# A change to a kernel

A Trainium2 kernel in raw Bass. Each change is traced through the code before it is run; then its result is given, and at the end why.

## The inputs

From the reference program:

~~~python
kernel_name = 'mk_adaln_d2_jaxref_r8_339e1a'
~~~

The reference program's inputs, by name, type and shape:

~~~text
L0_attn_x: float32 [2, 1024, 128]
L0_attn_W_in: float32 [512, 128]
L0_attn_conv_w: float32 [256, 4]
L0_attn_conv_b: float32 [256]
L0_attn_W_x: float32 [96, 256]
L0_attn_W_dt: float32 [256, 64]
L0_attn_b_dt: float32 [256]
L0_attn_A_log: float32 [256, 16]
L0_attn_D_param: float32 [256]
L0_attn_W_out: float32 [128, 256]
L0_ffn_router_w: float32 [8, 128]
L0_ffn_w1: float32 [8, 512, 128]
L0_ffn_b1: float32 [8, 512]
L0_ffn_w2: float32 [8, 128, 512]
L0_ffn_b2: float32 [8, 128]
L0_c: float32 [2, 128]
L0_wmod: float32 [128, 768]
L1_attn_rms_weight: float32 [128]
L1_attn_w_A: float32 [128, 128]
L1_attn_b_A: float32 [128]
L1_attn_w_x: float32 [128, 128]
L1_attn_w_sidegate: float32 [128, 128]
L1_attn_w_output: float32 [128, 128]
L1_attn_w_o: float32 [128, 128]
L1_ffn_router_w: float32 [16, 128]
L1_ffn_router_bias: float32 [16]
L1_ffn_bank_mag: float32 [16, 128, 256]
L1_ffn_bank_freq: float32 [16, 128, 256]
L1_ffn_bank_phase: float32 [16, 256]
L1_ffn_bank_down: float32 [16, 256, 128]
L1_ffn_norm_w: float32 [128]
L1_c: float32 [2, 128]
L1_wmod: float32 [128, 768]
~~~

## The kernel

This version passes the check below. Parts that the changes do not touch are left out, as marked.

~~~python
from contextlib import ExitStack
import concourse.bass as bass
from concourse import mybir
F32 = mybir.dt.float32
BF16 = mybir.dt.bfloat16
I32 = mybir.dt.int32
ALU = mybir.AluOpType
ACT = mybir.ActivationFunctionType
AX = mybir.AxisListType.X
P = 128
BATCH = 2
T = 2048
NTILE = T // P
CHUNK = 512
# ... lines 15 to 17 left out
C = 128
DIN = 256
ND = DIN // P
NS = 16
TAPS = 4
PAD = TAPS - 1
R = 64
E0, F0 = 8, 512
E1, H1 = 16, 256
FK0, FK1 = F0 // P, H1 // P
ST0 = (2 * T + E0 * (P - 1)) // P
ST0 += -ST0 % 4
ST1 = (2 * T + E1 * (P - 1)) // P
# ... lines 31 to 37 stand in the diff
LN_EPS = 1e-5
RMS_EPS1 = 1e-5
RMS_EPS2 = 1e-6
# ... lines 41 to 44 left out
TURN = 6.283185
PI = 3.141592653589793
SA, CA, GA, SB, CB, GB = range(6)
TP, C_BANK, Y_BANK = 0, 0, 6
DECAY = (1, 2, 5)
FRONT, BACK = 3, 4
XT1, PA, PX, PS, PG, BK1, XT2, SQ1 = range(8)
SCORE = (SQ1, XT1)
# ... lines 53 to 55 left out
RING = 4
# ... lines 57 to 59 left out
    at, out = 0, {}
# ... lines 61 to 64 left out
V, NVEC = columns([("conv", ND * TAPS), ("convb", ND), ("bdt", ND), ("alog", ND * NS), ("dskip", ND),
                   ("c", 2 * BATCH), ("rmsw", 1), ("ba", 1), ("rw0", E0), ("rw1", E1)])
K, NCONST = columns([("ident", P), ("tri", P), ("sel", NS), ("eiota", E1), ("jiota", ST1),
                     ("reset", E1 * NTILE)])
def adaln_two_layers(nc, x, consts, vecs, w_in, conv_rows, w_x, w_dt, w_out, w1, b1, w2, b2, wmod,
# ... lines 70 to 77 left out
    with ctx:
        start_at = 16512
        top = [start_at]
        def place(name, shape, dt=F32, at=None):
            size = 2 if dt == BF16 else 4
            for s in shape[1:]:
                size *= s
            begin = top[0] if at is None else at
            end = begin + (size + 31) // 32 * 32
            if at is None:
                top[0] = end
            assert end <= 229344, (name, end)
            return nc.alloc_sbuf_tensor_at(name, shape, dt, offset=begin), end
# ... lines 91 to 97 left out
        hT_at = top[0]
# ... lines 99 to 144 left out
        w2_s, e = place("w2_s", [P, E0, FK0, C], at=e)
# ... lines 146 to 155 left out
        freq, e = place("freq", [P, ST1, H1], at=f0_at)
# ... lines 157 to 187 left out
        assert e1 <= route_at + NRT * E1 * NTILE * 4
        dtlow, e1 = place("dtlow", [R, CHUNK], at=xcmp_at)
        assert e1 <= xcmp_at + ST1 * E1 * 4
        m_end = e
        mf_s, e = place("mf_s", [P, E1, 2 * H1], at=m_at)
        phase_s, e = place("phase_s", [P, E1, H1], at=e)
        w_end = e
        down_s, e = place("down_s", [P, E1, FK1, C], at=w_end - E1 * H1 * 4)
        assert e <= w_end
        xl0, e = place("xl0", [P, XR, C], at=w_end)
        xt0, e = place("xt0", [P, 2, P], at=e)
        hp0, e = place("hp0", [P, 2, F0], at=e)
        ht0, e = place("ht0", [P, 2, F0], at=e)
        ys0, e = place("ys0", [P, XR, C], at=e)
# ... lines 202 to 206 left out
        j_rows, e = place("j_rows", [P, 2, 2 * ST1, NTILE], BF16, at=e)
        j_hot, e = place("j_hot", [P, 2, ST1, NTILE], BF16, at=e)
        p_rep, e = place("p_rep", [P, P, NTILE], BF16, at=e)
        j_rep, e = place("j_rep", [P, ST1, NTILE], BF16, at=e)
# ... lines 211 to 215 left out
        picked, e = place("picked", [P, ST1], at=e)
        rows_f, e = place("rows_f", [P, 2, ST1], at=e)
        w4_s, e = place("w4_s", [P, 4, C], at=e)
        wo_s, e = place("wo_s", [P, C], at=e)
# ... lines 220 to 232 stand in the diff
            return ps[:, b, :] if n == 1 else ps[:, b:b + n, :]
        def chunk_of(buf, c):
            at = PAD + c % 2 * CHUNK
            return buf[:, c // 2, at:at + CHUNK]
        def decay_of(g, d):
            return bank(DECAY[(2 * g + d) % 3])
# ... lines 239 to 251 left out
        ident = cst[:, K["ident"]]
        conv_b, b_dt, d_skip = vec[:, V["convb"]], vec[:, V["bdt"]], vec[:, V["dskip"]]
        names = ("in_small in_x in_wmod in_ssm in_w1 in_l1 in_nw in_phase in_down zeros_set h_saved0 h_saved1 mod_silu mod_ps mod_done "
 "consts_b ln_stats ln_rstd h_ready hT_ps hT_sb conv_ps z_ps xc_ready zs_ready dbl_ps dtlow_sb "
 "dt_ps dt_taken softp_done dt_ready bcf_ready b_rows_saved z_raw xc_raw c_ps a_ready bu_ready scan_done prod_ready prod_pool "
 "sum_done y_ready o_ps x_added logit_ps logit_sb neg_ready pad_zeroed "
# ... lines 258 to 264 stand in the diff
        gathered = {(l, c): sem(f"gathered{l}_{c}") for l in range(2) for c in range(NCHUNK)}
        b_loaded = [sem(f"b_loaded{u}") for u in range(BRING)]
        c_loaded = [sem(f"c_loaded{u}") for u in range(CRING)]
        saved = [sem(f"rows_out{u}") for u in range(XR)]
        ROUND = (0, ST0 // XR)
        block = ctx.enter_context(nc.Block())
        @block.sync
        def _(sp):
            sp.dma_start(vec[:, :], vecs).then_inc(S["in_small"], 16)
            sp.dma_start(cst[:, :], consts).then_inc(S["in_small"], 16)
            for c in range(NCHUNK):
                sp.dma_start(x_tok[:, c * CT:(c + 1) * CT, :], x_rows[:, c * CT:(c + 1) * CT, :]).then_inc(S["in_x"], 16)
            sp.dma_start(wmod_s[:, :, :], wmod).then_inc(S["in_wmod"], 16)
            for dst, src in ((win_s[:, :], w_in), (convr_s[:, :, :], conv_rows.partition_broadcast(P)),
                             (wx_s[:, :, :], w_x), (wdt_s[:, :], w_dt), (wout_s[:, :, :], w_out)):
                sp.dma_start(dst, src).then_inc(S["in_ssm"], 16)
            later = []
            for e in range(E0):
                es = slice(e, e + 1)
                later += [(w1_s[:, es, :], w1[:, es, :], "in_w1"), (w2_s[:, es, :, :], w2[:, es, :, :], "in_w1")]
            later += [(b2_s[:, :, :], b2.partition_broadcast(P), "in_w1"), (nw_s[:, :], norm_w.partition_broadcast(P), "in_nw"),
# ... lines 286 to 291 stand in the diff
                else:
                    sp.wait_ge(S["rows1"], c + 1)
                rows = h_dram[l][1 + c * CHUNK:1 + (c + 1) * CHUNK, :].rearrange("(t p) c -> p t c", p=P)
                sp.dma_start(rows, h_tok[:, c * CT:(c + 1) * CT, :]).then_inc(S[f"h_saved{l}"], 16)
            sp.wait_ge(S["zeros_set"], 1)
            for l in range(2):
                sp.dma_start(h_dram[l][0:1, :], zero_s[0:1, :]).then_inc(S[f"h_saved{l}"], 16)
            for c in range(NCHUNK):
                sp.wait_ge(S["bcf_ready"], c + 1)
                sp.dma_start(b_rows[c], bc_f[:, c % 2, :]).then_inc(S["b_rows_saved"], 16)
                sp.wait_ge(S["b_rows_saved"], 16 * (c + 1))
                for k in range(c * NS // 2, (c + 1) * NS // 2):
                    n = 2 * k - c * NS
                    if k >= BRING:
                        sp.wait_ge(S["bu_ready"], 2 * (k - BRING + 1))
                    sp.dma_start(b_sb[:, k % BRING, :, :], b_rows[c, n:n + 2, :].partition_broadcast(P)).then_inc(b_loaded[k % BRING], 16)
                    if k >= CRING:
                        sp.wait_ge(S["prod_pool"], k - CRING + 1)
                    sp.dma_start(c_sb[:, k % CRING, :], b_rows[c, NS + n + 1, :].partition_broadcast(P)).then_inc(c_loaded[k % CRING], 16)
                    for dst, src, done in later[2 * k - 8:2 * k - 6] if k >= 4 else ():
                        sp.dma_start(dst, src).then_inc(S[done], 16)
# ... lines 313 to 316 left out
            sp.wait_ge(S["x_added"], NCHUNK)
            sp.dma_start(w4_s[:, :, :], w4).then_inc(S["in_l1"], 16)
            sp.dma_start(wo_s[:, :], wo).then_inc(S["in_l1"], 16)
            sp.dma_start(b1_s[:, :, :], b1.partition_broadcast(P)).then_inc(S["in_w1"], 16)
            sp.dma_start(mf_s[:, :, :], mf).then_inc(S["in_f1"], 16)
            sp.dma_start(phase_s[:, :, :], phase.partition_broadcast(P)).then_inc(S["in_phase"], 16)
            def load_rows(l, n, c, y):
                if c == 0:
                    for u in range(XR):
                        sp.wait_ge(saved[u], 16 * (ROUND[l] + n // XR))
                for k in range(2):
                    at = k * T + c * CHUNK
                    rows = y_dram[l][at:at + CHUNK, :].rearrange("(t p) c -> p t c", p=P)
                    sp.dma_start(y[k][:, c * CT:(c + 1) * CT, :], rows).then_inc(gathered[l, c], 16)
            for c in range(NCHUNK):
                load_rows(0, ST0, c, y0)
            for c in range(NCHUNK):
                save_rows(1, c)
            sp.wait_ge(S["up_sb1"], ST1 + GT)
            sp.dma_start(down_s[:, :, :, :], down).then_inc(S["in_down"], 16)
            for c in range(NCHUNK):
                load_rows(1, ST1, c, y1)
            for c in range(NCHUNK):
                sp.wait_ge(S["o_final"], c + 1)
                sp.dma_start(out_rows[:, c * CT:(c + 1) * CT, :], x_tok[:, c * CT:(c + 1) * CT, :]).then_inc(S["stored"], 16)
            sp.wait_ge(S["stored"], 16 * NCHUNK)
        @block.gpsimd
        def _(pool):
            chain = [0]
            def then(ins):
# ... lines 347 to 359 stand in the diff
                for k in range(2):
                    ks = slice(k * NTILE, (k + 1) * NTILE)
# ... lines 362 to 412 left out
            weigh_tiles(0, ST0)
            for j in range(XR):
                take_rows(0, j, xl0)
            for b in range(0, ST0, BATCHED):
# ... lines 417 to 423 stand in the diff
                then(nc.gpsimd.tensor_scalar(ln_rs[:, c, :], ln_mv[:, c, :, 1], LN_EPS, None, ALU.add))
                then(nc.gpsimd.tensor_tensor(ln_rs[:, c, :], ln_rs[:, c, :], eps_s[:, 3:4].broadcast_to([P, CT]), ALU.pow))
                nc.gpsimd.tensor_tensor(ln_nmr[:, c, :], ln_nmr[:, c, :], ln_rs[:, c, :], ALU.mult).then_inc(S[done], 1)
# ... lines 427 to 444 left out
            router_rows(1, 1, "t2_ps", 2, "rows1")
            router_rows(1, 2, "t2_ps", 3, "rows1")
# ... lines 447 to 455 stand in the diff
            def then(ins):
                chain[0] += 1
# ... lines 458 to 460 left out
            def rstd(s, c):
                act.wait_ge(S["ln_stats"], s * NCHUNK + c + 1)
                if s == 0:
                    then(nc.scalar.activation(ln_rs[:, c, :], ln_m2[:, c, :], ACT.Ln, bias=vec_eps(LN_EPS), scale=1.0 / C))
                else:
                    then(nc.scalar.activation(ln_rs[:, c, :], ln_mv[:, c, :, 1], ACT.Ln, bias=vec_eps(LN_EPS)))
                nc.scalar.activation(ln_rs[:, c, :], ln_rs[:, c, :], ACT.Exp, scale=-0.5).then_inc(S["ln_rstd"], 1)
# ... lines 468 to 476 left out
            def columns_first(c):
                act.wait_ge(S["hT_ps"], c + 1)
                act.wait_ge(S["pad_zeroed"], 1)
                nc.scalar.activation(chunk_of(hT, c), bank(TP), ACT.Copy).then_inc(S["hT_sb"], 1)
            def z_copy(c, d):
# ... lines 482 to 484 left out
                nc.scalar.activation(zsT[:, c % 2, d, :], bank(z_bank(c, d)), ACT.Copy).then_inc(S["z_raw"], 1)
# ... lines 486 to 518 left out
            def decays(g):
# ... lines 520 to 522 left out
                for d in range(ND):
                    if 2 * g + d >= 3:
                        act.wait_ge(S["scan_done"], 2 * g + d - 2)
                    nc.scalar.activation(decay_of(g, d), dtT[:, c % 2, d, :], ACT.Exp,
                                         scale=neg_a[:, d, n:n + 1]).then_inc(S["a_ready"], 1)
# ... lines 528 to 559 left out
            nc.scalar.activation(modT0[:, :, :], ps[:, Y_BANK, 0:BATCH * 2].rearrange("p (b k) -> p b k", k=2), ACT.Copy)
# ... lines 561 to 583 left out
            nc.scalar.activation(route[:, 8, 0:E0 * NTILE], route[:, 8, 0:E0 * NTILE], ACT.Exp).then_inc(S["pick_exp_done"], 1)
            def weigh_rows(l, st):
                for k in range(2):
                    act.wait_ge(S["j_hot_ready"], 2 * l + k + 1)
                    nc.scalar.activation(j_rows[:, k, st:2 * st, :], j_hot[:, k, 0:st, :], ACT.Copy,
                                         scale=p_next[:, 0:1]).then_inc(S["lo_ready"], 1)
# ... lines 590 to 610 stand in the diff
            nc.scalar.activation(mf_s[:, :, H1:2 * H1], mf_s[:, :, H1:2 * H1], ACT.Copy, scale=1.0 / (2 * PI)).then_inc(S["phase_done"], 1)
            nc.scalar.activation(phase_s[:, :, :], phase_s[:, :, :], ACT.Identity, bias=eps_s[:, 2:3], scale=1.0 / (2 * PI)).then_inc(S["phase_done"], 1)
            act.preload_act_table_set(LOG_EXP)
            def normed(c, rs_done, counted, done):
                act.wait_ge(S[rs_done], counted + c + 1)
                for t in range(CT):
                    ins = nc.scalar.activation(h_tok[:, c * CT + t, :], x_tok[:, c * CT + t, :], ACT.Identity,
                                               bias=ln_nmr[:, c, t:t + 1], scale=ln_rs[:, c, t:t + 1])
                ins.then_inc(S[done], 1)
            def columns_in(c):
# ... lines 621 to 623 left out
                nc.scalar.activation(chunk_of(hT, c), bank(XT1), ACT.Identity, bias=modT[:, b, 1:2], scale=modT[:, b, 0:1]).then_inc(S["hT1"], 1)
                if c:
                    act.wait_ge(S["ss_ps"], c)
                nc.scalar.activation(sq1[:, :], bank(XT1), ACT.Square, bias=modT[:, b, 1:2], scale=modT[:, b, 0:1]).then_inc(S["sq1"], 1)
            def rms_columns(c):
                act.wait_ge(S["ss_ps"], c + 1)
                then(nc.scalar.activation(xnT[:, c, :], bank(SQ1), ACT.Ln, bias=eps_s[:, 0:1]))
                nc.scalar.activation(xnT[:, c, :], xnT[:, c, :], ACT.Exp, scale=-0.5).then_inc(S["rms1"], 1)
            def sigmoids(c):
                cs = slice(c * CHUNK, (c + 1) * CHUNK)
                act.wait_ge(S["p4_ps"], 4 * c + 2)
                nc.scalar.activation(sideT[:, cs], bank(PS), ACT.Sigmoid).then_inc(S["p4_side"], 1)
                act.wait_ge(S["p4_ps"], 4 * c + 3)
                nc.scalar.activation(aT[:, cs], bank(PA), ACT.Sigmoid, bias=vec[:, V["ba"]]).then_inc(S["p4_a"], 1)
                act.wait_ge(S["p4_ps"], 4 * c + 4)
                nc.scalar.activation(gateT[:, cs], bank(PG), ACT.Sigmoid).then_inc(S["p4_gate"], 1)
            def columns_router(c):
                b = c // 2
                act.wait_ge(S["t2_ps"], c + 1)
                nc.scalar.activation(chunk_of(hT, c), bank(XT2), ACT.Identity, bias=modT[:, b, 3:4], scale=modT[:, b, 2:3]).then_inc(S["hT2"], 1)
# ... lines 644 to 671 left out
            normed_out(3)
            columns_router(3)
# ... lines 674 to 714 stand in the diff
                    ins = nc.scalar.activation(o1sq[:, t, :], o1[:, t, :], ACT.Square, scale=C ** -0.5, accum_out=ssum[:, t:t + 1])
                ins.then_inc(S["o_sq"], 1)
# ... lines 717 to 719 left out
                nc.scalar.activation(ss, ss, ACT.Exp, scale=-0.5).then_inc(S["o_rstd"], 1)
            def weigh_second(c):
                act.wait_ge(gathered[1, c], 16 * 2)
                for t in range(c * CT, (c + 1) * CT):
                    ins = nc.scalar.activation(y1[0][:, t, :], y1[0][:, t, :], ACT.Copy, scale=wts[:, 0, t:t + 1])
# ... lines 725 to 733 left out
        def _(pe):
            def transposes(c):
# ... lines 736 to 738 left out
                for t in range(CT):
                    last = nc.tensor.transpose(ps[:, TP, t * P:(t + 1) * P], h_tok[:, c * CT + t, :], ident)
                last.then_inc(S["hT_ps"], 1)
            def score_first(c):
                pe.wait_ge(S["hT_sb"], NCHUNK + c + 1)
                for t in range(CT):
                    last = nc.tensor.matmul(ps[:, BACK, t * E1:t * E1 + E0], hR[:, t * P:(t + 1) * P],
                                            vec[:, V["rw0"]], start=True, stop=True)
                last.then_inc(S["logit_ps"], 1)
            def ranks(l, e):
# ... lines 749 to 751 left out
                nc.tensor.matmul(ps[:, 2, 0:n], ones_b[:, :], mask_b[:, 0:n], start=True, stop=True).then_inc(S["rank_ps"], 1)
            def table(l, st):
                for k in range(2):
# ... lines 755 to 757 left out
                    for t in range(NTILE):
                        last = nc.tensor.matmul(ps[:, 3, 0:2 * st], p_hot[:, k, :, t], j_rows[:, k, 0:2 * st, t],
# ... lines 760 to 777 left out
            def conv(c, d):
# ... lines 779 to 783 left out
                for k in range(TAPS):
                    last = nc.tensor.matmul(bank(conv_bank(c, d)), wconv[:, k, d * P:(d + 1) * P], hT[:, b, lo + k:lo + k + CHUNK],
                                            start=k == 0, stop=k == TAPS - 1)
                last.then_inc(S["conv_ps"], 1)
            def low_rows(c):
                pe.wait_ge(S["xc_ready"], c + 1)
                for d in range(ND):
                    last = nc.tensor.matmul(ps[0:R + 2 * NS, dbl_bank(c), :], wx_s[:, d, :], xcT[:, c % 2, d, :], start=d == 0, stop=d == ND - 1)
# ... lines 792 to 806 left out
            def add_up(g):
                n = g % NS
                for d in range(ND):
                    last = nc.tensor.matmul(bank(Y_BANK + d), ident, prod[:, g % RING, d, :], start=n == 0, stop=n == NS - 1)
# ... lines 811 to 813 left out
            def project_out(c):
# ... lines 815 to 819 left out
                for t in range(CT):
                    for d in range(ND):
                        last = nc.tensor.matmul(ps[:, out_bank(c), t * P:(t + 1) * P], yT[:, d, t * P:(t + 1) * P],
                                                wout_g[:, c // 2, d, :], start=d == 0, stop=d == ND - 1)
                last.then_inc(S["o_ps"], 1)
            def rows_back(c):
# ... lines 826 to 830 left out
                for t in range(CT):
                    last = nc.tensor.transpose(ps[:, BACK, t * P:(t + 1) * P], h_tok[:, c * CT + t, :], ident)
# ... lines 833 to 848 left out
            for b in range(BATCH):
                for i, k in enumerate((CB, SB)):
                    last = nc.tensor.matmul(ps[:, Y_BANK, b * 2 + i:b * 2 + i + 1], mod[:, 0, b, k, :], ident[:, 0:1], start=True, stop=True)
# ... lines 852 to 884 left out
            ranks(0, E0)
            table(0, ST0)
            for b in range(BATCH):
                for i, k in enumerate((CA, SA, CB, SB)):
                    last = nc.tensor.matmul(ps[:, BACK, b * 4 + i:b * 4 + i + 1], mod[:, 1, b, k, :], ident[:, 0:1], start=True, stop=True)
            last.then_inc(S["modT_ps"], 1)
            def at(j):
# ... lines 892 to 900 stand in the diff
                nc.tensor.matmul(bank(2 + u), xt0[:, u, :], w1_s[:, bass.ds(e, 1), :].rearrange("p a f -> p (a f)"),
                                 start=True, stop=True).then_inc(S["up_ps0"], 1)
            def turn_h0(j, u):
                pe.wait_ge(S["up_sb0"], j + 3)
# ... lines 905 to 950 stand in the diff
            up0(n - 1, 1)
            turn_h0(n - 2, 0)
# ... lines 953 to 957 left out
            def rows_in(c):
# ... lines 959 to 961 left out
                for t in range(CT):
                    last = nc.tensor.transpose(ps[:, XT1, t * P:(t + 1) * P], h_tok[:, c * CT + t, :], ident)
                last.then_inc(S["t1_ps"], 1)
            def mean_square(c):
# ... lines 966 to 968 left out
                nc.tensor.matmul(bank(SQ1), ones_c[:, :], sq1[:, :], start=True, stop=True).then_inc(S["ss_ps"], 1)
            def project_in(c):
                pe.wait_ge(S["xn1"], c + 1)
                for m, b, free in ((1, PX, "b_gated"), (2, PS, "p4_side"), (0, PA, "p4_a"), (3, PG, "p4_gate")):
                    if c:
                        pe.wait_ge(S[free], c)
                    nc.tensor.matmul(bank(b), w4_s[:, m, :], xnT[:, c, :], start=True, stop=True).then_inc(S["p4_ps"], 1)
            def project_back(c):
# ... lines 977 to 980 left out
                for t in range(CT):
                    nc.tensor.matmul(ps[:, BK1, t * P:(t + 1) * P], gateT[:, c * CHUNK + t * P:c * CHUNK + (t + 1) * P],
                                     wo_g[:, c // 2, :], start=True, stop=False)
                    last = nc.tensor.matmul(ps[:, BK1, t * P:(t + 1) * P], h[:, t * P:(t + 1) * P], diag_g[:, c // 2, :],
                                            start=False, stop=True)
                last.then_inc(S["o1_ps"], 1)
            def rows_router(c):
# ... lines 988 to 990 left out
                for t in range(CT):
                    last = nc.tensor.transpose(ps[:, XT2, t * P:(t + 1) * P], h_tok[:, c * CT + t, :], ident)
                last.then_inc(S["t2_ps"], 1)
            def score_second(c):
# ... lines 995 to 999 left out
                for t in range(CT):
                    last = nc.tensor.matmul(ps[:, SCORE[c % 2], t * E1:(t + 1) * E1], h[:, t * P:(t + 1) * P], vec[:, V["rw1"]], start=True, stop=True)
                last.then_inc(S["logit_ps"], 1)
# ... lines 1003 to 1024 left out
            rows_router(3)
            score_second(3)
            ranks(1, E1)
# ... lines 1028 to 1069 stand in the diff
            def then(ins):
                chain[0] += 1
                ins.then_inc(S["dve_chain"], 1)
# ... lines 1073 to 1086 left out
            def modulate(c, scale, shift):
                h = h_tok[:, c * CT:(c + 1) * CT, :]
                wide = lambda k: mod[:, 0, c // 2, k, :].unsqueeze(1).broadcast_to([P, CT, C])
                then(nc.vector.tensor_tensor(h, h, wide(scale), ALU.mult))
# ... lines 1091 to 1336 left out
            dve.sem_inc(S["dn_sb0"], 2)
            def at(j):
                return slice(j, j + 1) if isinstance(j, int) else bass.ds(j, 1)
            def expert_of(l, j, n):
                return dve.value_load(tile_i[TAB:TAB + 1, l, at(j)], min_val=0, max_val=n - 1)
# ... lines 1342 to 1390 left out
            def gated_scan(c):
                cs = slice(c * CHUNK, (c + 1) * CHUNK)
                dve.wait_ge(S["p4_side"], c + 1)
                nc.vector.tensor_tensor(bT[:, cs], bank(PX), sideT[:, cs], ALU.mult).then_inc(S["b_gated"], 1)
# ... lines 1395 to 1400 left out
            def attention_in(c):
                xs = x_tok[:, c * CT:(c + 1) * CT, :]
                dve.wait_ge(S["o1_ps"], c + 1)
                nc.vector.tensor_tensor(xs, xs, bank(BK1).rearrange("p (t c) -> p t c", c=C), ALU.add).then_inc(S["x1_added"], 1)
# ... lines 1405 to 1423 left out
            scales(ST1)
            for c in range(NCHUNK):
                take_logits(1, c, E1, SCORE[c % 2])
                best_two(E1, slice(c * CT, (c + 1) * CT))
# ... lines 1428 to 1439 stand in the diff
                gs = bass.ds(g * GT, GT)
                dve.wait_ge(S["soft_l1"], g + 1)
# ... lines 1442 to 1500 stand in the diff
            def result(c):
                ss = ssum[:, c * CT:(c + 1) * CT]
# ... lines 1503 to 1569 left out
~~~

## The check

Each version is built for the chip and then run in the instruction-level simulator with its race detector on. The run must end, and the outputs must be finite and agree with the reference within bounds. A version can fail by a data race, a semaphore race, a deadlock, NaN or inf, wrong values, a read of memory that it has not written, or a refusal by the build. The simulator fills memory that was never written with NaN and refuses most reads of bytes that still belong to an earlier tile.

## Change 1, to the kernel above

~~~diff
--- before.py
+++ after.py
@@ -31,7 +31,6 @@
 ST1 += -ST1 % 4
 XR = 8
 BATCHED = 1
-AHEAD = 4
 PICKS = 2 * NTILE
 GT = 4
 NG = ST1 // GT
@@ -220,13 +219,13 @@
         wo_g, e = place("wo_g", [P, BATCH, C], at=e)
         mag, e = place("mag", [P, ST1, H1], at=w_end)
         xl1, e = place("xl1", [P, XR, C], at=h_at)
-        xt1, e = place("xt1", [P, 2, P], at=e)
+        xt1, e = place("xt1", [P, 2, 2 * P], at=e)
         assert e <= hT_at
         ys1, e = place("ys1", [P, XR, C], at=h_at)
-        hd1, e = place("hd1", [P, 2, H1], at=e)
-        ht1, e = place("ht1", [P, 2, H1], at=e)
+        ht1, e = place("ht1", [P, 2, 2 * H1], at=e)
         assert e <= hT_at
         fabs, e = place("fabs", [P, 2, GT, H1], at=hT_at)
+        hd1, e = place("hd1", [P, 2, GT, H1], at=hT_at)
         hold = route[:, 0:2 * GT, :].rearrange("p (q a) h -> p q a h", q=2)
         ps = ctx.enter_context(nc.psum_tensor("ps", [P, 8, CHUNK], F32))
         def bank(b, n=1):
@@ -258,7 +257,7 @@
  "mask_ready rank_ps pick_exp pick_exp_done tiles_ready j_hot_ready p_hot_ready hi_ready lo_ready table_ps rows_ready "
  "xt_ps0 xt_sb0 up_ps0 up_sb0 ht_ps0 ht_sb0 dn_ps0 dn_sb0 "
  "modT_ps prep_done y_scaled ln1 rs1 rms1 rs2 xhat1 t1_ps hT1 sq1 ss_ps xn1 o1_ps x1_added ln2 xhat2 t2_ps hT2 rows1 p4_ps p4_a p4_side p4_gate gated_y b_gated carried in_f1 "
- "xt_ps1 xt_sb1 up_ps1 up_abs1 up_sb1 soft_e1 soft_l1 theta1 whole1 turned1 cos1 tanh1 hid1 ht_ps1 ht_sb1 dn_ps1 dn_sb1 "
+ "xt_ps1 xt_sb1 up_ps1 up_abs1 mag_sb1 up_sb1 soft_e1 soft_l1 theta1 whole1 turned1 trig1 hid1 ht_ps1 ht_sb1 dn_ps1 dn_sb1 "
  "o_mix o_sq o_rstd o_final stored act_chain dve_chain pool_chain phase_done w_scaled").split()
         S = {n: sem(n) for n in names}
         loaded = [sem(f"rows_loaded{u}") for u in range(XR)]
@@ -286,6 +285,7 @@
                       (rb1_s[:, :], rbias1.partition_broadcast(P), "in_nw")]
             sp.sem_inc(S["xt_ps0"], 2)
             sp.sem_inc(S["xt_ps1"], 2)
+            sp.sem_inc(S["dn_sb1"], 2)
             def save_rows(l, c):
                 if l == 0:
                     sp.wait_ge(S["h_ready"], NCHUNK + c + 1)
@@ -347,13 +347,13 @@
                 chain[0] += 1
                 ins.then_inc(S["pool_chain"], 1)
                 pool.wait_ge(S["pool_chain"], chain[0])
-            def take_rows(l, j, xl, ahead=XR):
-                if j >= ahead:
-                    pool.wait_ge(S[f"xt_ps{l}"], j - ahead + 3)
+            def take_rows(l, j, xl):
+                if j >= XR:
+                    pool.wait_ge(S[f"xt_ps{l}"], j - XR + 3)
                 pool.indirect_dma_start(xl[:, j % XR, :], None, h_dram[l],
                                         bass.IndirectOffsetOnAxis(ap=rows_i[:, 0, j:j + 1], axis=0)).then_inc(loaded[j % XR], 16)
-            def put_rows(l, j, ys):
-                pool.wait_ge(S[f"dn_sb{l}"], j + 3)
+            def put_rows(l, j, ys, copied):
+                pool.wait_ge(S[f"dn_sb{l}"], copied + 3)
                 pool.indirect_dma_start(y_dram[l], bass.IndirectOffsetOnAxis(ap=rows_i[:, 1, j:j + 1], axis=0),
                                         ys[:, j % XR, :], None).then_inc(saved[j % XR], 16)
             def weigh_tiles(l, st):
@@ -417,7 +417,7 @@
                 for j in range(b + XR, min(b + XR + BATCHED, ST0)):
                     take_rows(0, j, xl0)
                 for j in range(b, b + BATCHED):
-                    put_rows(0, j, ys0)
+                    put_rows(0, j, ys0, j)
             def inverse_std(c, moments_done, done):
                 pool.wait_ge(S[moments_done], c + 1)
                 nc.gpsimd.tensor_scalar(ln_nmr[:, c, :], ln_mv[:, c, :, 0], -1.0, None, ALU.mult)
@@ -447,9 +447,9 @@
             router_rows(1, 3, "t2_ps", 4, "rows1")
             weigh_tiles(1, ST1)
             for j in range(ST1):
-                take_rows(1, j, xl1, AHEAD)
+                take_rows(1, j, xl1)
             for j in range(ST1):
-                put_rows(1, j, ys1)
+                put_rows(1, j, ys1, j // 2)
         @block.scalar
         def _(act):
             chain = [0]
@@ -590,21 +590,21 @@
             weigh_rows(0, ST0)
             act.sem_inc(S["xt_sb0"], 2)
             act.sem_inc(S["ht_sb0"], 2)
-            def copy_xt(l, xt, j, u):
-                act.wait_ge(S[f"xt_ps{l}"], j + 3)
-                nc.scalar.activation(xt[:, u, :], ps[:, u, 0:P], ACT.Copy).then_inc(S[f"xt_sb{l}"], 1)
+            def copy_xt(j, u):
+                act.wait_ge(S["xt_ps0"], j + 3)
+                nc.scalar.activation(xt0[:, u, :], ps[:, u, 0:P], ACT.Copy).then_inc(S["xt_sb0"], 1)
             def relu_ht(j, u):
                 act.wait_ge(S["ht_ps0"], j + 3)
                 nc.scalar.activation(ht0[:, u, :], bank(4 + u), ACT.Relu).then_inc(S["ht_sb0"], 1)
-            copy_xt(0, xt0, 0, 0)
-            copy_xt(0, xt0, 1, 1)
+            copy_xt(0, 0)
+            copy_xt(1, 1)
             with act.Fori(0, (ST0 - 4) // 4) as i:
                 for k in range(4):
-                    copy_xt(0, xt0, i * 4 + (k + 2), k % 2)
+                    copy_xt(i * 4 + (k + 2), k % 2)
                     relu_ht(i * 4 + k, k % 2)
             for j in range(ST0 - 4, ST0):
                 if j + 2 < ST0:
-                    copy_xt(0, xt0, j + 2, j % 2)
+                    copy_xt(j + 2, j % 2)
                 relu_ht(j, j % 2)
             act.wait_ge(S["in_f1"], 16)
             act.wait_ge(S["in_phase"], 16)
@@ -674,41 +674,56 @@
             act.wait_ge(S["pick_exp"], 2)
             nc.scalar.activation(route[:, 8, 0:NTILE], route[:, 8, 0:NTILE], ACT.Exp).then_inc(S["pick_exp_done"], 1)
             weigh_rows(1, ST1)
-            act.sem_inc(S["xt_sb1"], 2)
             act.sem_inc(S["theta1"], 2)
-            copy_xt(1, xt1, 0, 0)
+            act.sem_inc(S["mag_sb1"], 2)
+            def copy_xt1(p, u):
+                act.wait_ge(S["xt_ps1"], p * 2 + 4)
+                nc.scalar.activation(xt1[:, u, :], ps[:, u, 0:2 * P], ACT.Copy).then_inc(S["xt_sb1"], 1)
+            def freq_abs(p, u, q):
+                act.wait_ge(S["up_ps1"], p * 2 + 2)
+                nc.scalar.activation(fabs[:, q, 2 * u:2 * u + 2, :], ps[:, 2 + 2 * u:4 + 2 * u, H1:2 * H1], ACT.Abs).then_inc(S["up_abs1"], 1)
+            def mag_copy(p, u):
+                nc.scalar.activation(mag[:, bass.ds(p * 2, 2), :], ps[:, 2 + 2 * u:4 + 2 * u, 0:H1], ACT.Copy).then_inc(S["mag_sb1"], 1)
             def soft_exp(g, q):
-                act.wait_ge(S["up_abs1"], g * GT + GT)
+                act.wait_ge(S["up_abs1"], g * 2 + 2)
                 nc.scalar.activation(fabs[:, q, :, :], fabs[:, q, :, :], ACT.Exp, scale=-2 * PI).then_inc(S["soft_e1"], 1)
             def soft_log(g, q):
                 act.wait_ge(S["soft_e1"], g + 1)
                 nc.scalar.activation(fabs[:, q, :, :], fabs[:, q, :, :], ACT.Ln, bias=1.0).then_inc(S["soft_l1"], 1)
-            def group_abs(g, q, last=False, g1=None):
+            def up_group(g, q, g1=None, last=False):
                 act.wait_ge(S["theta1"], g + 1)
-                for k in range(GT):
-                    j = g * GT + k
-                    if not (last and k == GT - 1):
-                        copy_xt(1, xt1, j + 1, (k + 1) % 2)
-                    act.wait_ge(S["up_ps1"], j + 3)
-                    nc.scalar.activation(fabs[:, q, k, :], ps[:, 2 + k, H1:2 * H1], ACT.Abs).then_inc(S["up_abs1"], 1)
-                    if g1 is not None:
-                        if k == 0:
-                            soft_exp(g1, 1 - q)
-                        if k == 1:
-                            soft_log(g1, 1 - q)
-            group_abs(0, 0)
+                freq_abs(g * 2, 0, q)
+                if not last:
+                    copy_xt1(g * 2 + 2, 0)
+                mag_copy(g * 2, 0)
+                if g1 is not None:
+                    soft_exp(g1, 1 - q)
+                freq_abs(g * 2 + 1, 1, q)
+                if not last:
+                    copy_xt1(g * 2 + 3, 1)
+                if g1 is not None:
+                    soft_log(g1, 1 - q)
+                mag_copy(g * 2 + 1, 1)
+            copy_xt1(0, 0)
+            copy_xt1(1, 1)
+            up_group(0, 0)
             with act.Fori(0, NG // 2 - 1) as i:
                 for q in range(2):
-                    group_abs(i * 2 + (q + 1), 1 - q, g1=i * 2 + q)
-            group_abs(NG - 1, 1, last=True, g1=NG - 2)
+                    up_group(i * 2 + (q + 1), 1 - q, g1=i * 2 + q)
+            up_group(NG - 1, 1, g1=NG - 2, last=True)
             soft_exp(NG - 1, 1)
             soft_log(NG - 1, 1)
+            def trig(g):
+                gs = bass.ds(g * GT, GT)
+                nc.scalar.activation(mag[:, gs, :], mag[:, gs, :], ACT.Tanh)
+                nc.scalar.activation(freq[:, gs, :], freq[:, gs, :], ACT.Sin, scale=-TURN).then_inc(S["trig1"], 1)
             act.preload_act_table_set(SILU_TANH_SIN)
+            act.wait_ge(S["mag_sb1"], 2 + 2 * NG)
+            act.wait_ge(S["turned1"], NG - 1)
+            with act.Fori(0, NG - 1) as g:
+                trig(g)
             act.wait_ge(S["turned1"], NG)
-            with act.Fori(0, NG) as g:
-                gs = bass.ds(g * GT, GT)
-                nc.scalar.activation(mag[:, gs, :], mag[:, gs, :], ACT.Tanh).then_inc(S["tanh1"], 1)
-                nc.scalar.activation(freq[:, gs, :], freq[:, gs, :], ACT.Sin, scale=-TURN).then_inc(S["cos1"], 1)
+            trig(NG - 1)
             def squares(c):
                 act.wait_ge(S["o_mix"], c + 1)
                 for t in range(c * CT, (c + 1) * CT):
@@ -892,9 +907,9 @@
                 return slice(j, j + 1) if isinstance(j, int) else bass.ds(j, 1)
             def expert_of(l, j, n):
                 return pe.value_load(tile_i[TAB:TAB + 1, l, at(j)], min_val=0, max_val=n - 1)
-            def turn_x(l, xl, j, j2, u):
-                pe.wait_ge(loaded[u], j2 * 16 + 16 * (ROUND[l] + 1))
-                nc.tensor.transpose(ps[:, u % 2, 0:P], xl[:, u, :], ident).then_inc(S[f"xt_ps{l}"], 1)
+            def turn_x(j, j2, u):
+                pe.wait_ge(loaded[u], j2 * 16 + 16)
+                nc.tensor.transpose(ps[:, u % 2, 0:P], xl0[:, u, :], ident).then_inc(S["xt_ps0"], 1)
             def up0(j, u):
                 e = expert_of(0, j, E0)
                 pe.wait_ge(S["xt_sb0"], j + 3)
@@ -905,46 +920,44 @@
                 for k in range(FK0):
                     last = nc.tensor.transpose(ps[:, 4 + u, k * P:(k + 1) * P], hp0[:, u, k * P:(k + 1) * P], ident)
                 last.then_inc(S["ht_ps0"], 1)
-            def down_rows(l, j, u, n, fk, ht, w, e_n):
-                e = expert_of(l, j, e_n)
-                pe.wait_ge(S[f"ht_sb{l}"], j + 3)
-                pe.wait_ge(S[f"dn_sb{l}"], j + 1)
-                for k in range(fk):
-                    last = nc.tensor.matmul(ps[:, 6 + u, 0:C], ht[:, u, k * P:(k + 1) * P],
-                                            w[:, bass.ds(e, 1), k, :].rearrange("p a c -> p (a c)"), start=k == 0, stop=k == fk - 1)
-                last.then_inc(S[f"dn_ps{l}"], 1)
             def down0(j, u):
-                down_rows(0, j, u, ST0, FK0, ht0, w2_s, E0)
+                e = expert_of(0, j, E0)
+                pe.wait_ge(S["ht_sb0"], j + 3)
+                pe.wait_ge(S["dn_sb0"], j + 1)
+                for k in range(FK0):
+                    last = nc.tensor.matmul(ps[:, 6 + u, 0:C], ht0[:, u, k * P:(k + 1) * P],
+                                            w2_s[:, bass.ds(e, 1), k, :].rearrange("p a c -> p (a c)"), start=k == 0, stop=k == FK0 - 1)
+                last.then_inc(S["dn_ps0"], 1)
             pe.wait_ge(S["tiles_ready"], 1)
             pe.wait_ge(S["in_w1"], 16 * (2 * E0 + 2))
             pe.sem_inc(S["up_ps0"], 2)
             pe.sem_inc(S["ht_ps0"], 2)
             pe.sem_inc(S["dn_ps0"], 2)
-            turn_x(0, xl0, 0, 0, 0)
-            turn_x(0, xl0, 1, 0, 1)
+            turn_x(0, 0, 0)
+            turn_x(1, 0, 1)
             up0(0, 0)
-            turn_x(0, xl0, 2, 0, 2)
+            turn_x(2, 0, 2)
             up0(1, 1)
             turn_h0(0, 0)
             for j in (2, 3):
-                turn_x(0, xl0, j + 1, 0, j + 1)
+                turn_x(j + 1, 0, j + 1)
                 up0(j, j % 2)
                 turn_h0(j - 1, 1 - j % 2)
                 down0(j - 2, j % 2)
             with pe.Fori(0, (ST0 - XR) // XR) as i:
                 for k in range(XR):
                     j, u = i * XR + (k + 4), k % 2
-                    turn_x(0, xl0, j + 1, i + (k + 5) // XR, (k + 5) % XR)
+                    turn_x(j + 1, i + (k + 5) // XR, (k + 5) % XR)
                     up0(j, u)
                     turn_h0(j - 1, 1 - u)
                     down0(j - 2, u)
             for j in (ST0 - 4, ST0 - 3):
-                turn_x(0, xl0, j + 1, (j + 1) // XR, (j + 1) % XR)
+                turn_x(j + 1, (j + 1) // XR, (j + 1) % XR)
                 up0(j, j % 2)
                 turn_h0(j - 1, 1 - j % 2)
                 down0(j - 2, j % 2)
             n = ST0
-            turn_x(0, xl0, n - 1, (n - 1) // XR, (n - 1) % XR)
+            turn_x(n - 1, (n - 1) // XR, (n - 1) % XR)
             up0(n - 2, 0)
             turn_h0(n - 3, 1)
             down0(n - 4, 0)
@@ -1028,42 +1041,54 @@
             table(1, ST1)
             pe.wait_ge(S["tiles_ready"], 2)
             pe.wait_ge(S["phase_done"], 2)
-            def up1(j, u):
-                e = expert_of(1, j, E1)
-                pe.wait_ge(S["xt_sb1"], j + 3)
-                pe.wait_ge(S["up_sb1"], j + 1)
-                nc.tensor.matmul(bank(2 + u), xt1[:, u % 2, :], mf_s[:, bass.ds(e, 1), :].rearrange("p a f -> p (a f)"),
-                                 start=True, stop=True).then_inc(S["up_ps1"], 1)
-            pe.sem_inc(S["up_ps1"], 2)
-            turn_x(1, xl1, 0, 0, 0)
-            with pe.Fori(0, NG // 2 - 1) as i:
-                for k in range(2 * GT):
-                    j = i * (2 * GT) + k
-                    turn_x(1, xl1, j + 1, i + (k + 1) // XR, (k + 1) % XR)
-                    up1(j, k % GT)
-            for j in range(ST1 - 2 * GT, ST1):
-                if j + 1 < ST1:
-                    turn_x(1, xl1, j + 1, (j + 1) // XR, (j + 1) % XR)
-                up1(j, j % GT)
-            def turn_h1(j, u):
-                pe.wait_ge(S["hid1"], j + 1)
-                for k in range(FK1):
-                    last = nc.tensor.transpose(ps[:, 4 + u, k * P:(k + 1) * P], hd1[:, u, k * P:(k + 1) * P], ident)
+            def turn_pair(i, j):
+                for t in (j, j + 1):
+                    pe.wait_ge(loaded[t % XR], i * 16 + 16 * (ROUND[1] + t // XR + 1))
+                    nc.tensor.transpose(ps[:, j // 2 % 2, t % 2 * P:(t % 2 + 1) * P], xl1[:, t % XR, :], ident).then_inc(S["xt_ps1"], 1)
+            def up_pair(p, u):
+                pe.wait_ge(S["xt_sb1"], p + 1)
+                pe.wait_ge(S["up_sb1"], p * 2 + 2)
+                pe.wait_ge(S["mag_sb1"], p + 1)
+                for t in range(2):
+                    e = expert_of(1, p * 2 + t, E1)
+                    nc.tensor.matmul(bank(2 + 2 * u + t), xt1[:, u, t * P:(t + 1) * P], mf_s[:, bass.ds(e, 1), :].rearrange("p a f -> p (a f)"),
+                                     start=True, stop=True).then_inc(S["up_ps1"], 1)
+            turn_pair(0, 0)
+            turn_pair(0, 2)
+            with pe.Fori(0, ST1 // XR - 1) as i:
+                for h in range(XR // 2):
+                    up_pair(i * (XR // 2) + h, h % 2)
+                    turn_pair(i, 2 * h + 4)
+            for p in range((ST1 - XR) // 2, ST1 // 2):
+                up_pair(p, p % 2)
+                if p + 2 < ST1 // 2:
+                    turn_pair(0, 2 * p + 4)
+            def turn_h1(p, g, u, q):
+                pe.wait_ge(S["hid1"], g + 1)
+                for t in range(2):
+                    for k in range(FK1):
+                        last = nc.tensor.transpose(ps[:, 4 + u, (t * FK1 + k) * P:(t * FK1 + k + 1) * P],
+                                                   hd1[:, q, 2 * u + t, k * P:(k + 1) * P], ident)
                 last.then_inc(S["ht_ps1"], 1)
-            def down1(j, u):
-                down_rows(1, j, u, ST1, FK1, ht1, down_s, E1)
-            pe.sem_inc(S["ht_ps1"], 2)
-            pe.sem_inc(S["dn_ps1"], 2)
-            turn_h1(0, 0)
+            def down_pair(p, u):
+                pe.wait_ge(S["ht_sb1"], p + 1)
+                pe.wait_ge(S["dn_sb1"], p + 1)
+                for t in range(2):
+                    e = expert_of(1, p * 2 + t, E1)
+                    for k in range(FK1):
+                        last = nc.tensor.matmul(ps[:, 6 + u, t * C:(t + 1) * C], ht1[:, u, (t * FK1 + k) * P:(t * FK1 + k + 1) * P],
+                                                down_s[:, bass.ds(e, 1), k, :].rearrange("p a c -> p (a c)"), start=k == 0, stop=k == FK1 - 1)
+                last.then_inc(S["dn_ps1"], 1)
+            turn_h1(0, 0, 0, 0)
             pe.wait_ge(S["in_down"], 16)
-            with pe.Fori(0, NG // 2 - 1) as i:
-                for k in range(2 * GT):
-                    turn_h1(i * (2 * GT) + (k + 1), 1 - k % 2)
-                    down1(i * (2 * GT) + k, k % 2)
-            for j in range(ST1 - 2 * GT, ST1):
-                if j + 1 < ST1:
-                    turn_h1(j + 1, 1 - j % 2)
-                down1(j, j % 2)
+            with pe.Fori(0, ST1 // XR - 1) as i:
+                for h in range(XR // 2):
+                    turn_h1(i * (XR // 2) + (h + 1), i * 2 + (h + 1) // 2, (h + 1) % 2, (h + 1) // 2 % 2)
+                    down_pair(i * (XR // 2) + h, h % 2)
+            for p in range((ST1 - XR) // 2, ST1 // 2):
+                if p + 1 < ST1 // 2:
+                    turn_h1(p + 1, (p + 1) // 2, (p + 1) % 2, (p + 1) // 2 % 2)
+                down_pair(p, p % 2)
         @block.vector
         def _(dve):
             chain = [0]
@@ -1428,12 +1453,12 @@
             pick(1, E1, ST1)
             dve.wait_ge(S["phase_done"], 2)
             dve.sem_inc(S["up_sb1"], GT)
-            def take_up(j, u):
+            def take_up(g, k):
+                j = g * GT + k
                 e = expert_of(1, j, E1)
                 js = bass.ds(j, 1)
-                dve.wait_ge(S["up_abs1"], j + 1)
-                nc.vector.tensor_copy(mag[:, js, :].rearrange("p a h -> p (a h)"), ps[:, 2 + u, 0:H1])
-                nc.vector.scalar_tensor_tensor(out=freq[:, js, :].rearrange("p a h -> p (a h)"), in0=ps[:, 2 + u, H1:2 * H1], scalar=0.0,
+                dve.wait_ge(S["up_abs1"], g * 2 + (k // 2 + 1))
+                nc.vector.scalar_tensor_tensor(out=freq[:, js, :].rearrange("p a h -> p (a h)"), in0=ps[:, 2 + k, H1:2 * H1], scalar=0.0,
                                                in1=phase_s[:, bass.ds(e, 1), :].rearrange("p a h -> p (a h)"),
                                                op0=ALU.max, op1=ALU.add).then_inc(S["up_sb1"], 1)
             def argument(g, q):
@@ -1442,59 +1467,62 @@
                 dve.wait_ge(S["up_sb1"], g * GT + 2 * GT)
                 nc.vector.scalar_tensor_tensor(out=freq[:, gs, :], in0=fabs[:, q, :, :], scalar=1.0 / (2 * PI), in1=freq[:, gs, :],
                                                op0=ALU.mult, op1=ALU.add).then_inc(S["theta1"], 1)
-            def turn(g, q):
+            def whole_turns(g, q):
                 gs = bass.ds(g * GT, GT)
                 dve.wait_ge(S["theta1"], g + 3)
                 nc.vector.tensor_scalar(hold[:, q, :, :], freq[:, gs, :], MAGIC, None, ALU.add).then_inc(S["whole1"], 1)
+            def part_turns(g, q):
+                gs = bass.ds(g * GT, GT)
                 dve.wait_ge(S["whole1"], g + 1)
                 nc.vector.scalar_tensor_tensor(out=freq[:, gs, :], in0=hold[:, q, :, :], scalar=-MAGIC, in1=freq[:, gs, :],
                                                op0=ALU.add, op1=ALU.subtract).then_inc(S["turned1"], 1)
-            def take_group(g, g1=None, q=0):
-                for k in range(GT):
-                    take_up(g * GT + k, k)
-                    if g1 is not None and k == 1:
-                        argument(g1, q)
-                    if g1 is not None and k == 2:
-                        turn(g1, q)
+            def take_group(g, g2=None, q=0):
+                take_up(g, 0)
+                if g2 is not None:
+                    whole_turns(g2, q)
+                take_up(g, 1)
+                if g2 is not None:
+                    part_turns(g2, q)
+                take_up(g, 2)
+                take_up(g, 3)
             take_group(0)
+            take_group(1)
+            argument(0, 0)
             with dve.Fori(0, NG // 2 - 1) as i:
                 for q in range(2):
-                    take_group(i * 2 + (q + 1), i * 2 + q, q)
-            take_group(NG - 1, NG - 2, 0)
+                    take_group(i * 2 + (q + 2), i * 2 + q, q)
+                    argument(i * 2 + (q + 1), 1 - q)
+            whole_turns(NG - 2, 0)
+            part_turns(NG - 2, 0)
             argument(NG - 1, 1)
-            turn(NG - 1, 1)
-            dve.sem_inc(S["ht_sb1"], 2)
-            dve.sem_inc(S["dn_sb1"], 2)
-            def hidden(j, g, u):
-                js = bass.ds(j, 1)
-                dve.wait_ge(S["cos1"], g + 1)
-                nc.vector.tensor_tensor(hd1[:, u, :], mag[:, js, :].rearrange("p a h -> p (a h)"), freq[:, js, :].rearrange("p a h -> p (a h)"),
-                                        ALU.mult).then_inc(S["hid1"], 1)
-            def copy_ht(j, u):
-                dve.wait_ge(S["ht_ps1"], j + 3)
-                nc.vector.tensor_copy(ht1[:, u, :], ps[:, 4 + u, 0:H1]).then_inc(S["ht_sb1"], 1)
-            def copy_y(j, g, k):
-                dve.wait_ge(S["dn_ps1"], j + 3)
-                if g is not None:
-                    dve.wait_ge(saved[k], g * 16 + 16 * ROUND[1])
-                nc.vector.tensor_copy(ys1[:, k, :], ps[:, 6 + k % 2, 0:C]).then_inc(S["dn_sb1"], 1)
-            hidden(0, 0, 0)
-            hidden(1, 0, 1)
+            whole_turns(NG - 1, 1)
+            part_turns(NG - 1, 1)
+            def hidden(g, q):
+                gs = bass.ds(g * GT, GT)
+                dve.wait_ge(S["trig1"], g + 1)
+                nc.vector.tensor_tensor(hd1[:, q, :, :], mag[:, gs, :], freq[:, gs, :], ALU.mult).then_inc(S["hid1"], 1)
+            def copy_ht(p, u):
+                dve.wait_ge(S["ht_ps1"], p + 1)
+                nc.vector.tensor_copy(ht1[:, u, :], bank(4 + u)).then_inc(S["ht_sb1"], 1)
+            def copy_y(p, h, stored):
+                dve.wait_ge(S["dn_ps1"], p + 1)
+                if stored is not None:
+                    for t in range(2):
+                        dve.wait_ge(saved[2 * h + t], stored * 16 + 16 * ROUND[1])
+                nc.vector.tensor_copy(ys1[:, 2 * h:2 * h + 2, :].rearrange("p t c -> p (t c)"), ps[:, 6 + h % 2, 0:2 * C]).then_inc(S["dn_sb1"], 1)
+            def down_steps(p, g, stored, last=False):
+                for h in range(XR // 2):
+                    if h % 2 == 0 and not (last and h):
+                        hidden(g + (h // 2 + 1), 1 - h // 2)
+                    if not (last and h == XR // 2 - 1):
+                        copy_ht(p + (h + 1), (h + 1) % 2)
+                    copy_y(p + h, h, stored)
+            hidden(0, 0)
             copy_ht(0, 0)
-            def down_steps(j0, g, stored):
-                for k in range(XR):
-                    hidden(j0 + (k + 2), g + (k + 2) // GT, k % 2)
-                    copy_ht(j0 + (k + 1), (k + 1) % 2)
-                    copy_y(j0 + k, stored, k)
             down_steps(0, 0, None)
             with dve.Fori(0, ST1 // XR - 2) as i:
-                down_steps(i * XR + XR, i * 2 + 2, i + 1)
-            for j in range(ST1 - XR, ST1):
-                if j + 2 < ST1:
-                    hidden(j + 2, (j + 2) // GT, j % 2)
-                if j + 1 < ST1:
-                    copy_ht(j + 1, (j + 1) % 2)
-                copy_y(j, j // XR, j % XR)
+                down_steps(i * (XR // 2) + XR // 2, i * 2 + 2, i + 1)
+            down_steps((ST1 - XR) // 2, NG - 2, ST1 // XR - 1, last=True)
             nc.vector.tensor_tensor(mod[:, 1, :, GB, :], mod[:, 1, :, GB, :], nw_s[:, :].unsqueeze(1).broadcast_to([P, BATCH, C]),
                                     ALU.mult).then_inc(S["dve_chain"], 1)
             chain[0] += 1
~~~

### Trace

1. Hunks in order.
- `AHEAD` is removed.
- `xt1` becomes [P,2,256], `ht1` [P,2,512], and `hd1` [P,2,4,256] moves to `hT_at`, over `fabs`.
- Semaphores: `mag_sb1` and `trig1` replace `cos1` and `tanh1`.
- The preset of `dn_sb1` moves to `sp`.
- `take_rows` always runs XR ahead; `put_rows` takes `copied`, which is `j` in layer 0 and `j // 2` in layer 1.
- ScalarE `copy_xt` becomes layer 0 only.
- ScalarE layer 1 works in pairs: `copy_xt1` (banks 0, 1), `freq_abs` and the new `mag_copy` (banks 2 to 5), `trig`.
- PE `turn_x` and `down0` are inlined for layer 0.
- PE layer 1: `turn_pair` (banks 0, 1), `up_pair` (2 to 5), `turn_h1` (4, 5), `down_pair` (6, 7).
- DVE `take_up` loses the `mag` copy; `turn` is split and delayed; `hidden`, `copy_ht` and `copy_y` work per group or pair.

2. Constants. ST0 = 5112 // 128 = 39, rounded to 40. ST1 = 6128 // 128 = 47, rounded to 48. NG = 12, 24 pairs, ROUND[1] = 5.

3. Space. From `h_at`: `xl1` 4096 + `xt1` 2048 = 6144 bytes; `ys1` 4096 + `ht1` 4096 = 8192, the same end as the former 4096 + 2048 + 2048. `hd1` takes 8192 bytes, exactly the size of `fabs`. Both asserts hold.

4. Layer 0. `turn_x` waits `j2 * 16 + 16`, which is the old expression at ROUND[0] = 0. `down0` and `copy_xt` carry the old waits and operands, so the instruction streams are unchanged.

5. Loads and input transposes. Can a gather overwrite an unread slot of `xl1`? `take_rows` for j = 8 waits `xt_ps1 >= 3`, the preset 2 plus the transpose of tile 0; j = 47 waits 42, tile 39. The slot is free. `turn_pair(0, 0)` waits `loaded[0] >= 96`, five layer 0 loads plus one. At i = 4, h = 3 the tiles are 42 and 43, slots 2 and 3, count 64 + 112 = 176. The tail `turn_pair(0, 46)` waits 16 × 11 = 176, the final value. `turn_pair` for pair p + 2 rewrites bank p % 2 after `up_pair(p)` has passed `xt_sb1 >= p + 1`, so ScalarE has finished reading it. `copy_xt1(p)` waits 2p + 4, both transposes, and follows `freq_abs(p - 2)`, whose wait `up_ps1 >= 2p - 2` covers both matmuls that read that `xt1` slot.

6. PE reuse of banks 2 to 5. `up_pair(p)` waits `up_sb1 >= 2p + 2`: for p = 2 that is 6, the preset 4 plus tiles 0 and 1; for p = 23 it is 48, through tile 43. It waits `mag_sb1 >= p + 1`: preset 2 plus `mag_copy(p - 2)`. `freq_abs(p - 2)` precedes those `take_up` calls through `up_abs1`. The writer is kept apart from all three readers.

7. The readers of banks 2 to 5 against each other. Before the change ScalarE read bank 2 + k once, incremented `up_abs1`, and DVE made both of its reads after `dve.wait_ge(S["up_abs1"], j + 1)`. Does that hand-over survive? For g = 0 ScalarE issues `freq_abs(0, 0, 0)` (`up_abs1` = 1), `copy_xt1(2, 0)`, then `mag_copy(0, 0)`, which reads `ps[:, 2:4, 0:H1]` on all 128 partitions. DVE `take_up(0, 0)` and `take_up(0, 1)` wait only `up_abs1 >= 1` and read `ps[:, 2, H1:2 * H1]` and `ps[:, 3, H1:2 * H1]`. `mag_copy` has no wait. The wait before it, `xt_ps1 >= 8`, depends on `turn_pair(0, 4)` after `up_pair(0)`, whose `up_sb1 >= 2` is met by the preset, so no DVE read lies behind it. DVE never waits on `mag_sb1`. For a middle pair, p = 11, `copy_xt1(13)` follows `up_pair(11)`, which covers tiles up to 19, while `mag_copy(11)` shares banks 4 and 5 with tiles 22 and 23. In the last group the copy is skipped and `mag_copy(22, 0)` directly follows the increment that releases `take_up(11, 0)`. The Trainium skill, "PSUM — Partial Sum Buffer", states that two engines on one bank and quadrant at once collide, ScalarE read against VectorE read included and at disjoint columns too, and that guarding goes by bank, not by address. All 24 pairs have this unordered ScalarE and VectorE access: a PSUM bank conflict.

8. Progress and `fabs`. `up_group(g)` waits `theta1 >= g + 1`, the preset 2 plus `argument(g - 2)`, the last reader of `fabs[q]`. DVE runs `take_group(0)`, `take_group(1)`, `argument(0, 0)`; that needs `soft_l1 >= 1`, issued inside `up_group(1)`, which needs only the preset. `take_group(2)` needs `up_group(2)`, released by `argument(0)`. The loop ends with `take_group(11)` and `argument(10)`. `soft_exp(g)` waits `up_abs1 >= 2g + 2`, both halves. No cycle forms.

9. `trig`. `mag_sb1 >= 26` is 2 + 24 copies. `turned1 >= 11` covers groups 0 to 10 in the loop, and 12 the last. `hold[q]` is rewritten by `whole_turns(g + 2)` after `theta1 >= g + 5`, raised by a DVE instruction issued after `part_turns(g)`. `trig1` rides on the Sin that follows the Tanh on the strict FIFO ScalarE queue, while `hidden` reads both results; this rests on in-order completion and comes later than step 7.

10. `hd1` over `fabs`. `hidden(0, 0)` waits `trig1 >= 1`, which lies behind `turned1 >= 11`; `hidden(1, 1)` follows `part_turns(11)` on DVE, which is chained by `whole1` and `theta1` to `argument(11)`. `hidden(g + 1)` replaces group g − 1, pairs 2g − 2 and 2g − 1, after `copy_ht(2g)` passed `ht_ps1 >= 2g + 1`. PE waits `hid1 >= g + 1` before reading. `turn_h1` first writes bank 4 after `hid1`, hence after the last `mag_copy`.

11. Down path. `turn_h1(p + 1)` reuses a bank after `down_pair(p - 1)` passed `ht_sb1 >= p`. `copy_ht(p + 1)` follows `copy_y(p - 1)` and its `dn_ps1 >= p`. `down_pair(p)` waits `dn_sb1 >= p + 1`, preset 2 plus `copy_y(p - 2)`. The two accumulation groups in bank 6 + u are sequential: group t = 0 ends before the `start` of t = 1, which clears bits and leaves data. `put_rows` for j = 47 waits 26 = 2 + 24. `copy_y` with `stored = 1` waits 96, with 5 waits 160: the previous store of that slot. The preset of `dn_sb1` stands early in the `sp` stream, before loads that PE waits on. The counts agree.

12. Weighing. Sizes, counts and write-after-read guards close in steps 3 to 6 and 8 to 11, with the Tanh ordering a late and lesser doubt. The missing order between `mag_copy` and `take_up` on banks 2 to 5 exists on every schedule and is first met at pair 0 of layer 1. The forecast is a data race in the form of a PSUM bank conflict; a pass would need the detector to overlook two reads of one bank.

Verdict before the run: it fails with a data race (chance of passing: 17 in 100).

### Result

The version failed with a data race.

~~~text
PsumBankConflict: PSUM bank conflict (core 0): DVE READ(ps) and the earlier Activation READ(ps) both use PSUM bank 2, partitions 0-31, and nothing orders them: the earlier instruction is Activation instruction #424 and engine DVE is only synchronized with Activation instructions through #422.
Prior Instruction I-2258 : ACT Activation out=[dt.float32@mag_156_set:[[12288, 128], [1, 512]]] in=[dt.float32@ps_set+1024:[[4096, 128], [512, 2], [1, 256]], 0, 1, 0] func=ActivationFunctionType.Copy  update:S[mag_sb1]++1
Current Instruction I-7493 : DVE TensorScalarPtr out=[dt.float32@freq_102_set:[[12288, 128], [1, 256]]] in=[dt.float32@ps_set+1280:[[4096, 128], [1, 256]], 0, dt.float32@phase_s_132_set:R[DVE_tmp_7498][[4096, 128], [1, 256]]] op0=AluOpType.max reverse0=False op1=AluOpType.add reverse1=False apply_transpose=False is_tensor_scalar_addr=False is_scalar_tensor_tensor=True is_tensor_tensor_scan=False negate_second_output=False  update:S[up_sb1]++1
~~~

## Trying a fix

Step 7 found this. ACT #424, I-2258, is `mag_copy(0, 0)`; DVE's I-7493 is the first `take_up` on bank 2, synchronized only through #422, `freq_abs`. The repair makes every `take_up` wait for its pair's `mag_sb1`, preset 2 included, for all 24 pairs.

~~~diff
--- before.py
+++ after.py
@@ -1458,5 +1458,5 @@
                 e = expert_of(1, j, E1)
                 js = bass.ds(j, 1)
-                dve.wait_ge(S["up_abs1"], g * 2 + (k // 2 + 1))
+                dve.wait_ge(S["mag_sb1"], g * 2 + (k // 2 + 3))
                 nc.vector.scalar_tensor_tensor(out=freq[:, js, :].rearrange("p a h -> p (a h)"), in0=ps[:, 2 + k, H1:2 * H1], scalar=0.0,
                                                in1=phase_s[:, bass.ds(e, 1), :].rearrange("p a h -> p (a h)"),
~~~

The count is 2 + (p + 1) at p = 2g + k // 2, from 3 to 26; `mag_copy(p)` follows `freq_abs(p)` on ScalarE, so both reads precede `take_up`. `up_group(g)` needs `argument(g - 2)`, which DVE issues before `take_group(g)`, and `copy_xt1(p + 2)` needs only `up_pair(p)`: no cycle. Remaining risks are the `mag` region, now written by ScalarE over buffers partly left out, and the single `trig1` increment. Chance of passing: 83 in 100.

The patched version passed the check.

The run confirms that making `take_up` wait on `mag_sb1` clears the conflict; the patched version was not run on a chip. It is a cure: both ScalarE reads now come first. From group 1 on, the `take_up` calls of pair u = 1 also wait behind `soft_log`, which stands before that `mag_copy`. With the new wait kept, `mag_copy` could stand directly after `freq_abs`; that placing was not run, and moving it without the wait would leave the two reads unordered. "needs only `up_pair(p)`" is false: `xt_ps1` also needs `turn_pair`'s two transposes and their `loaded` waits.

## Why change 1 failed

The rule that decides the case comes from the Trainium skill, "PSUM — Partial Sum Buffer": two engines on one bank and quadrant at once collide, read against read and disjoint columns included. When the reads overlap, a chip raises the collision error and readers mostly get wrong data. Before the change VectorE made both reads after `dve.wait_ge(S["up_abs1"], j + 1)`, which followed ScalarE's one read of that bank.

The trace in hindsight. Step 7 decided it, with the engines, the bank and the first pair. Step 3's sums (6144, 8192, 8192) recount, and both asserts follow from them: the earlier kernel passed with its end at 8192 bytes from `h_at`, and the new ends are 8192 and 6144. Step 8's "which needs only the preset" holds for the `theta1` wait alone: the `freq_abs` calls of `up_group(1)` also need `up_pair(2)` and `up_pair(3)`, whose `up_sb1` waits are for `take_up` calls of group 0. DVE issues those before `argument(0, 0)`, so still no cycle forms. The doubt of step 9, the Tanh covered by the increment on the Sin, stands unchanged in the patched version, so the checker accepts it; that settles nothing about the chip. The counts of steps 5, 10 and 11 belong to lines that the patched version keeps, `up_ps1 >= 2p - 2` of step 5 included. The order that step 6 draws from `up_abs1`, `freq_abs` before `take_up`, now comes through `mag_sb1`.

To carry over. When a PSUM read moves to another engine, list every access to that bank and quadrant, reads and writes alike, and find what orders each pair of accesses that lie on different engines; disjoint columns and read-only access do not remove the collision.
